# A change to a kernel

A Trainium2 kernel in Tile for eight cores. Each change is traced through the code before it is run; then its result is given, and at the end why.

## The inputs

From the reference program:

~~~python
kernel_name = 'mk_sandwich_d2_jaxref_r4_243eb2'
~~~

The reference program's inputs, by name, type and shape, before any split over the cores:

~~~text
L0_attn_hidden_states: bfloat16 [2, 1024, 512]
L0_attn_Wq: bfloat16 [512, 512]
L0_attn_Wk: bfloat16 [512, 512]
L0_attn_Wv: bfloat16 [512, 512]
L0_attn_Wo: bfloat16 [512, 512]
L0_ffn_w_gate: bfloat16 [2048, 512]
L0_ffn_w_up: bfloat16 [2048, 512]
L0_ffn_w_down: bfloat16 [512, 2048]
L1_attn_q_a_w: bfloat16 [384, 512]
L1_attn_q_a_ln_w: bfloat16 [384]
L1_attn_q_b_w: bfloat16 [3072, 384]
L1_attn_kv_a_w: bfloat16 [192, 512]
L1_attn_kv_a_ln_w: bfloat16 [128]
L1_attn_kv_b_w: bfloat16 [4096, 128]
L1_attn_o_w: bfloat16 [512, 2048]
L1_ffn_w_gate_up: bfloat16 [4096, 512]
L1_ffn_w_proj: bfloat16 [512, 2048]
~~~

## The kernel

This version passes the check below.

~~~python
import math
import ml_dtypes
import numpy as np
import concourse.bass as bass
from concourse import mybir
BF = mybir.dt.bfloat16
F32 = mybir.dt.float32
I32 = mybir.dt.int32
ALU = mybir.AluOpType
ACTF = mybir.ActivationFunctionType
AX = mybir.AxisListType
ALL8 = ("core_a", "core_b", "hbm")
GROUPS = [list(range(8))]
def input_shard_spec():
    return {
        "L0_ffn_w_gate": (ALL8, None),
        "L0_ffn_w_up": (ALL8, None),
        "L0_ffn_w_down": (None, ALL8),
        "L1_attn_q_b_w": (ALL8, None),
        "L1_attn_kv_b_w": (ALL8, None),
        "L1_attn_o_w": (None, ALL8),
        "L1_ffn_w_gate_up": (ALL8, None),
        "L1_ffn_w_proj": (None, ALL8),
    }
def _bf(a):
    return np.ascontiguousarray(a, dtype=np.float32).astype(ml_dtypes.bfloat16)
def _rope(dim):
    inv = 1.0 / 10000.0 ** (np.arange(0, dim, 2, dtype=np.float32) / dim)
    fr = np.outer(np.arange(1024, dtype=np.float32), inv)
    emb = np.concatenate([fr, fr], -1)
    return np.cos(emb), np.sin(emb)
def _rot_lhsT(dim):
    m = np.zeros((128, 128), np.float32)
    for p in range(128):
        d, base = p % dim, p - p % dim
        if d < dim // 2:
            m[base + d + dim // 2, p] = -1.0
        else:
            m[base + d - dim // 2, p] = 1.0
    return m
def _own_tokens(c):
    return np.array([128 * k + 16 * c + r for k in range(8) for r in range(16)])
def _tables():
    p = np.arange(128)
    c0, s0 = _rope(32)
    t0 = np.zeros((8, 128, 2, 128), np.float32)
    for c in range(8):
        tok = 128 * c + np.arange(128)
        t0[c, :, 0, :] = c0[tok][:, p % 32].T
        t0[c, :, 1, :] = s0[tok][:, p % 32].T
    c1, s1 = _rope(64)
    t1 = np.zeros((8, 128, 2 * 256 + 2 * 64 + 16), np.float32)
    for c in range(8):
        tok = _own_tokens(c)
        ct, st = c1[tok][:, p % 64].T, s1[tok][:, p % 64].T
        t1[c, :, 0:128], t1[c, :, 128:256] = ct, ct
        t1[c, :, 256:384], t1[c, :, 384:512] = st, st
        t1[c, :, 512:576] = c1[tok]
        sn = s1[tok].copy()
        sn[:, :32] *= -1.0
        t1[c, :, 576:640] = sn
        t1[c, :, 640:656] = -30000.0 * (p[:, None] > (16 * c + np.arange(16))[None, :])
    tri = -30000.0 * (p[:, None] > p[None, :])
    const = np.concatenate([np.eye(128), _rot_lhsT(32), _rot_lhsT(64), tri], axis=1)
    return _bf(t0), _bf(t1), _bf(const)
def kernel(tc, ins, outs):
    from contextlib import ExitStack
    nc = tc.nc
    with ExitStack() as es:
        E = mybir.EngineType
        es.enter_context(tc.manual_schedule(engines={E.PE, E.Activation, E.DVE, E.Pool, E.SP}))
        _body(tc, nc, ins, outs[0], es)
def _body(tc, nc, ins, out, es):
    from contextlib import ExitStack
    x_in = ins["L0_attn_hidden_states"]
    t0_np, t1_np, const_np = _tables()
    t0_d = nc.inline_tensor(t0_np, name="rope0")
    t1_d = nc.inline_tensor(t1_np, name="rope1")
    const_d = nc.inline_tensor(const_np, name="consts")
    V, A, P, T = nc.vector, nc.scalar, nc.gpsimd, nc.tensor
    top = es.enter_context(tc.sbuf_pool(name="top", bufs=1))
    st = es.enter_context(tc.sbuf_pool(name="st", bufs=2))
    pp = es.enter_context(tc.psum_pool(name="pp", bufs=2))
    def tl(shape, dt, name, pool=None):
        return (pool or top).tile(shape, dt, name=name)
    def psA(shape, dt=F32):
        return pp.tile(shape, dt, name="psA", tag="A")
    def psB(shape, dt=F32):
        return pp.tile(shape, dt, name="psB", tag="B")
    def psF(shape, dt=F32):
        return pp.tile(shape, dt, name="psF", tag="F")
    ffp = [tl([128, 8, 512], BF, "ff%d" % i) for i in range(6)]
    qabs = [tl([128, 8, 512], BF, "qabs%d" % h) for h in range(2)]
    qpe = tl([128, 8, 384], BF, "qpe")
    ckv_b = [tl([128, 8, 2, 128], BF, "ckv%d" % b) for b in range(2)]
    xres = [tl([128, 512], F32, "xres%d" % b) for b in range(2)]
    const = tl([128, 512], BF, "const")
    ident, rot32, rot64, tri = (const[:, i * 128:(i + 1) * 128] for i in range(4))
    t1 = tl([128, 656], BF, "t1")
    ones = tl([128, 128], BF, "ones")
    aT = tl([128, 4, 576], BF, "aT")
    q_send = [tl([128, 384], BF, "q_send%d" % h) for h in range(2)]
    qpe_send = tl([128, 384], BF, "qpe_send")
    wov_send = [tl([128, 512], BF, "wov_send%d" % h) for h in range(2)]
    ckv_send = [tl([128, 2, 128], BF, "ckv_send%d" % b) for b in range(2)]
    lnw = tl([128, 4], BF, "lnw")
    lnwf = tl([128, 4], F32, "lnwf")
    warm = tl([128, 512], BF, "warm")
    l0 = ExitStack()
    L0 = l0.enter_context(tc.sbuf_pool(name="L0", bufs=1))
    xbf = tl([128, 2, 512], BF, "xbf", L0)
    t0 = tl([128, 2, 128], BF, "t0", L0)
    q_all = tl([128, 8, 128], BF, "q_all", L0)
    k_all = tl([128, 8, 128], BF, "k_all", L0)
    v_all = tl([128, 8, 128], BF, "v_all", L0)
    vpad = [tl([128, 8, 128], BF, "vpad%d" % u, L0) for u in range(4)]
    at_send = tl([128, 8, 128], BF, "at_send", L0)
    at_all = tl([128, 8, 128], BF, "at_all", L0)
    f0_send = [tl([128, 512], BF, "f0_send%d" % i, L0) for i in range(6)]
    nat_f1 = tl([128, 3072], BF, "nat_f1")
    l0a = ExitStack()
    L0a = l0a.enter_context(tc.sbuf_pool(name="L0a", bufs=1))
    nat_w = {n: tl([128, 4, 512], BF, "nat_" + n, L0a) for n in "kqv"}
    wT = {n: tl([128, 4, 512], BF, "wT_" + n, L0a) for n in "kqv"}
    x0 = tl([128, 2, 512], BF, "x0", L0a)
    qk_send = {n: tl([128, 8, 128], BF, n + "_send", L0a) for n in "kq"}
    v_send = tl([128, 8, 128], BF, "v_send", L0a)
    nat_g = tl([128, 2, 512], BF, "nat_g", L0a)
    nat_u = tl([128, 2, 512], BF, "nat_u", L0a)
    nat_d = tl([128, 4, 256], BF, "nat_d", L0a)
    pid = nc.sync.partition_id()
    SP, AQ = nc.sync.dma_start, nc.scalar.dma_start
    wv = {n: ins["L0_attn_W" + n].rearrange("(a p) h -> p a h", p=128) for n in "kqvo"}
    xv = x_in.rearrange("b (c p) h -> c p b h", c=8)
    AQ(out=nat_w["k"][:], in_=wv["k"])
    AQ(out=const[:], in_=const_d[:, :])
    SP(out=x0[:], in_=xv[bass.ds(pid, 1)].rearrange("o p b h -> (o p) b h"))
    AQ(out=nat_w["q"][:], in_=wv["q"])
    SP(out=t0[:], in_=t0_d[bass.ds(pid, 1)].rearrange("o p a t -> (o p) a t"))
    SP(out=nat_w["v"][:], in_=wv["v"])
    SP(out=nat_g[:], in_=ins["L0_ffn_w_gate"].rearrange("(a p) h -> p a h", p=128))
    SP(out=nat_u[:], in_=ins["L0_ffn_w_up"].rearrange("(a p) h -> p a h", p=128))
    SP(out=nat_d[:], in_=ins["L0_ffn_w_down"].rearrange("(a p) h -> p a h", p=128))
    V.memset(warm[:], 0.0)
    scr = st.tile([128, 8], F32, name="scr")
    A.activation(out=scr[:, 0:1], in_=warm[:, 0:1], func=ACTF.Exp)
    wps = psB([128, 512])
    for _ in range(14):
        T.matmul(wps[:], lhsT=warm[:, 0:128], rhs=warm[:], start=True, stop=True)
    mhalf = tl([128, 2], F32, "mhalf")
    P.memset(mhalf[:], -0.5)
    P.memset(ones[:], 1.0)
    def rstd_of(var, eps, scale=1.0, n=1):
        r = st.tile([128, 2 * n], F32, name="rstd%d" % n, bufs=4)
        v, y = r[:, 0:n], r[:, n:2 * n]
        if isinstance(eps, float):
            P.tensor_scalar(out=v, in0=var, scalar1=scale, scalar2=eps, op0=ALU.mult, op1=ALU.add)
        else:
            P.tensor_tensor(out=v, in0=var, in1=eps, op=ALU.add)
        P.tensor_tensor(out=y, in0=v, in1=mhalf[:, 0:n], op=ALU.pow)
        return y
    def stats(src, mv):
        s = st.tile([128, 6], F32, name="bns", bufs=4)
        V.bn_stats(out=s[:], in_=src)
        V.bn_aggr(out=mv, in_=s[:])
    def ln_stats(src, eps=1e-5):
        mv = st.tile([128, 2], F32, name="mv", bufs=4)
        stats(src, mv[:])
        return mv[:, 0:1], rstd_of(mv[:, 1:2], eps)
    def ln_apply(dst, src, m, r):
        V.tensor_scalar(out=dst, in0=src, scalar1=m, scalar2=r, op0=ALU.subtract, op1=ALU.mult)
    def residual(b, psum, src, dst):
        m, r = ln_stats(psum)
        yield
        V.scalar_tensor_tensor(out=dst, in0=psum, scalar=r, in1=src, op0=ALU.mult, op1=ALU.add)
        m2, r2 = ln_stats(dst)
        yield
        xn_b[b] = st.tile([128, 512], BF, name="xn")
        ln_apply(xn_b[b][:], dst, m2, r2)
        yield
        mr = st.tile([128, 1], F32, name="mr")
        V.tensor_scalar(out=mr[:], in0=m, scalar1=r, scalar2=-1.0, op0=ALU.mult, op1=ALU.mult)
        A.activation(out=dst, in_=dst, func=ACTF.Identity, bias=mr[:])
    chains = []
    def tick(n=1):
        for _ in range(n):
            if chains:
                try:
                    next(chains[0])
                except StopIteration:
                    chains.pop(0)
    wo_y, xn_b, xT_b = {}, {}, {}
    def transp(xn, name, eng=None):
        xT = st.tile([128, 4, 128], BF, name=name)
        ps = psF([128, 4, 128], BF)
        for kt in range(4):
            T.transpose(out=ps[:, kt, :], in_=xn[:, kt * 128:(kt + 1) * 128], identity=ident)
        cp(eng or A, xT[:], ps[:])
        return xT
    def cp(eng, dst, src):
        if eng is A:
            A.copy(out=dst, in_=src)
        else:
            eng.tensor_copy(out=dst, in_=src)
    cc1_cm = tc.collective(
        replica_groups=GROUPS,
        shared_outs=[k_all[:], q_all[:], v_all[:], at_all[:]] + [t[:] for t in ffp] + [qabs[0][:, :, 0:384], qabs[1][:, :, 0:384], qpe[:]] + [t[:] for t in ckv_b],
        sems=16)
    cc1 = cc1_cm.__enter__()
    def bcast(cc, i, dst, src, a2a=False):
        if a2a:
            cc.remote_dma_broadcast_einops(dst, src, remote_sem=cc.sems[i], rearrange="R p S f -> S p R f")
        else:
            cc.remote_dma_broadcast_einops(dst, src, remote_sem=cc.sems[i], repeat="R p f -> S p R f")
        cc.wait_inc(cc.sems[i], 16, acquire=[dst])
    def w_transpose(n, engs):
        for hf in range(2):
            ps = psF([128, 4, 2, 128], BF)
            for a in range(2):
                for kt in range(4):
                    T.transpose(out=ps[:, kt, a, :], in_=nat_w[n][:, 2 * hf + a, kt * 128:(kt + 1) * 128], identity=ident)
            cp(engs[hf], wT[n][:, :, hf * 256:hf * 256 + 256].rearrange("p k (a f) -> p k a f", a=2), ps[:])
    w_transpose("k", (A, A))
    w_transpose("q", (A, A))
    mv0 = st.tile([128, 2, 2], F32, name="mv0")
    for b in range(2):
        stats(x0[:, b, :], mv0[:, b, :])
    r0 = rstd_of(mv0[:, :, 1], 1e-5, 1.0, 2)
    xT0 = []
    xn0 = [st.tile([128, 512], BF, name="xn") for b in range(2)]
    for b in range(2):
        ln_apply(xn0[b][:], x0[:, b, :], mv0[:, b, 0:1], r0[:, b:b + 1])
    w_transpose("v", (A, A))
    for b in range(2):
        xT0.append(transp(xn0[b], "xT", V))
    for u in range(4):
        P.memset(vpad[u][:], 0.0)
        c = (64 if u < 2 else 0) + 32 * (u % 2)
        P.memset(vpad[u][:, :, c:c + 32], 1.0)
    def qk_mm(n):
        ps = psA([128, 8, 128])
        for S in range(8):
            for kt in range(4):
                for b in range(2):
                    T.matmul(ps[64 * b:64 * b + 64, S, :], lhsT=wT[n][:, kt, S * 64:S * 64 + 64],
                             rhs=xT0[b][:, kt, :], start=kt == 0, stop=kt == 3)
        return ps
    def qk_ab(ps):
        ab = []
        for hf in range(2):
            raw = st.tile([128, 4, 128], BF, name="qk_raw")
            cp(A, raw[:], ps[:, 4 * hf:4 * hf + 4, :])
            t = st.tile([128, 2, 4, 128], BF, name="qk_ab", tag="w2a", bufs=4)
            for i in range(2):
                V.tensor_tensor(out=t[:, i], in0=raw[:], in1=t0[:, i:i + 1, :].to_broadcast([128, 4, 128]), op=ALU.mult)
            ab.append(t)
        return ab
    def qk_rope(n, ab):
        for hf in range(2):
            ps2 = psB([128, 4, 128])
            for i, m in enumerate((ident, rot32)):
                T.matmul(ps2[:], lhsT=m, rhs=ab[hf][:, i], start=i == 0, stop=i == 1)
            cp(V if hf else A, qk_send[n][:, 4 * hf:4 * hf + 4, :], ps2[:])
    def v_proj(b):
        ps = psB([128, 512])
        for kt in range(4):
            T.matmul(ps[:], lhsT=xT0[b][:, kt, :], rhs=wT["v"][:, kt, :], start=kt == 0, stop=kt == 3)
        cp(A if b else V, v_send[:, :, b * 64:b * 64 + 64], ps[:].rearrange("p (s f) -> p s f", s=8))
    pk = qk_mm("k")
    abk = qk_ab(pk)
    pq = qk_mm("q")
    abq = qk_ab(pq)
    qk_rope("k", abk)
    bcast(cc1, 0, k_all[:], qk_send["k"][:], a2a=True)
    qk_rope("q", abq)
    bcast(cc1, 1, q_all[:], qk_send["q"][:], a2a=True)
    for b in range(2):
        v_proj(b)
    bcast(cc1, 2, v_all[:], v_send[:], a2a=True)
    for a in range(2):
        ps = psF([128, 2, 4, 128], BF)
        for i, w in enumerate((nat_g, nat_u)):
            for kt in range(4):
                T.transpose(out=ps[:, i, kt, :], in_=w[:, a, kt * 128:(kt + 1) * 128], identity=ident)
        for i in range(2):
            cp(A if i else V, f0_send[2 * a + i][:].rearrange("p (k f) -> p k f", k=4), ps[:, i])
    ps = psF([128, 2, 4, 128], BF)
    for i in range(2):
        for a in range(4):
            T.transpose(out=ps[:, i, a, :], in_=nat_d[:, a, i * 128:(i + 1) * 128], identity=ident)
    for i in range(2):
        cp(A if i else V, f0_send[4 + i][:].rearrange("p (k f) -> p k f", k=4), ps[:, i])
    for i in range(4):
        bcast(cc1, 3 + i, ffp[i][:], f0_send[i][:])
    l0a.close()
    L0b = l0.enter_context(tc.sbuf_pool(name="L0b", bufs=1, reuse_waits="tile"))
    kpad = [tl([128, 1024], BF, "kpad%d" % u, L0b) for u in range(4)]
    nat_w["o"] = tl([128, 4, 512], BF, "nat_o4", L0b)
    wo2 = tl([128, 8, 512], BF, "wo2", L0b)
    nat_qb = tl([128, 2, 384], BF, "nat_qb", L0b)
    nat_qp = tl([128, 384], BF, "nat_qp", L0b)
    nat_kb = tl([128, 4, 128], BF, "nat_kb", L0b)
    nat_o = tl([128, 4, 256], BF, "nat_o", L0b)
    nat_qa = tl([128, 4, 512], BF, "nat_qa", L0b)
    nat_kva = tl([64, 512], BF, "nat_kva", L0b)
    for u in range(4):
        (V if u < 2 else P).memset(kpad[u][:], 0.0)
    SP(out=nat_w["o"][:], in_=wv["o"])
    SP(out=lnw[:, 0:3], in_=ins["L1_attn_q_a_ln_w"].rearrange("(a p) -> p a", p=128))
    SP(out=lnw[:, 3:4], in_=ins["L1_attn_kv_a_ln_w"].rearrange("(a p) -> p a", p=128))
    xs = x_in.rearrange("b (k c r) h -> c b k r h", k=8, c=8)
    for b in range(2):
        SP(out=xbf[:, b, :], in_=xs[bass.ds(pid, 1), b].rearrange("o k r h -> (o k) r h"))
    qb = ins["L1_attn_q_b_w"].rearrange("(h d) f -> d h f", h=2)
    SP(out=nat_qb[:], in_=qb[0:128])
    for h in range(2):
        SP(out=nat_qp[64 * h:64 * h + 64, :], in_=ins["L1_attn_q_b_w"][192 * h + 128:192 * h + 192, :])
    SP(out=nat_kb[:], in_=ins["L1_attn_kv_b_w"].rearrange("(a p) f -> p a f", p=128))
    SP(out=nat_qa[:, 0:3, :], in_=ins["L1_attn_q_a_w"].rearrange("(a p) f -> p a f", p=128))
    SP(out=nat_qa[:, 3, :], in_=ins["L1_attn_kv_a_w"][0:128, :])
    SP(out=nat_kva[:], in_=ins["L1_attn_kv_a_w"][128:192, :])
    SP(out=nat_o[:], in_=ins["L1_attn_o_w"].rearrange("(a p) f -> p a f", p=128))
    SP(out=t1[:], in_=t1_d[bass.ds(pid, 1)].rearrange("o p f -> (o p) f"))
    SP(out=nat_f1[:, 0:2048].rearrange("p (a h) -> p a h", a=4), in_=ins["L1_ffn_w_gate_up"].rearrange("(a p) h -> p a h", p=128))
    SP(out=nat_f1[:, 2048:3072].rearrange("p (a h) -> p a h", a=4), in_=ins["L1_ffn_w_proj"].rearrange("(a p) h -> p a h", p=128))
    defer = []
    def late(eng, dst, src):
        defer.append(lambda: cp(eng, dst, src))
    def flush():
        while defer:
            defer.pop(0)()
    def side_wo(q):
        ps = psF([128, 2, 4, 128], BF)
        for i in range(2):
            for a in range(4):
                R = 2 * q + i
                for d in range(2):
                    T.transpose(out=ps[64 * d:64 * d + 64, i, a, :], in_=nat_w["o"][:, a, 64 * R:64 * R + 64], identity=ident)
        late(V, wo2[:, 2 * q:2 * q + 2, :].rearrange("p r (a f) -> p r a f", a=4), ps[:])
    def side_qa(a):
        ps = psF([128, 4, 128], BF)
        for kt in range(4):
            T.transpose(out=ps[:, kt, :], in_=nat_qa[:, a, kt * 128:(kt + 1) * 128], identity=ident)
        late(V, aT[:, :, a * 128:(a + 1) * 128], ps[:])
    def side_kva():
        ps = psF([128, 4, 64], BF)
        for kt in range(4):
            T.transpose(out=ps[:, kt, :], in_=nat_kva[:, kt * 128:(kt + 1) * 128], identity=ident[0:64, 0:64])
        late(V, aT[:, :, 512:576], ps[:])
    def side_qp():
        ps = psF([128, 3, 128], BF)
        for kt in range(3):
            T.transpose(out=ps[:, kt, :], in_=nat_qp[:, kt * 128:(kt + 1) * 128], identity=ident)
        defer.append(lambda: V.tensor_tensor(out=qpe_send[:].rearrange("p (k f) -> p k f", k=3), in0=ps[:],
                        in1=lnwf[:, 0:3].unsqueeze(2).to_broadcast([128, 3, 128]), op=ALU.mult))
    def side_qabs(h):
        ps = psF([128, 3, 128])
        for kt in range(3):
            T.matmul(ps[:, kt, :], lhsT=nat_qb[:, h, kt * 128:(kt + 1) * 128], rhs=nat_kb[:, 2 * h, :], start=True, stop=True)
        defer.append(lambda: V.tensor_tensor(out=q_send[h][:].rearrange("p (k f) -> p k f", k=3), in0=ps[:],
                     in1=lnwf[:, 0:3].unsqueeze(2).to_broadcast([128, 3, 128]), op=ALU.mult))
    oT = {}
    def side_oT(h):
        ps = psF([128, 4, 128], BF)
        for a in range(4):
            T.transpose(out=ps[:, a, :], in_=nat_o[:, a, h * 128:(h + 1) * 128], identity=ident)
        oT[h] = st.tile([128, 4, 128], BF, name="oT")
        late(V, oT[h][:], ps[:])
    def side_wov(h):
        ps = psF([128, 512])
        T.matmul(ps[:], lhsT=nat_kb[:, 2 * h + 1, :], rhs=oT[h][:], start=True, stop=True)
        defer.append(lambda: V.tensor_scalar(out=wov_send[h][:], in0=ps[:], scalar1=lnwf[:, 3:4], scalar2=None, op0=ALU.mult))
    qsum = tl([128, 48], F32, "qsum")
    qscl = tl([128, 3, 48], BF, "qscl")
    def quant_sum(i):
        V.tensor_reduce(out=qsum[:, 8 * i:8 * i + 8], in_=nat_f1[:, 512 * i:512 * i + 512].rearrange("p (g e) -> p g e", e=64),
                        axis=AX.X, op=ALU.add, apply_absolute_value=True)
    def quant_scale():
        V.tensor_scalar(out=qscl[:, 0], in0=qsum[:], scalar1=1.0 / 64.0, scalar2=1e-8, op0=ALU.mult, op1=ALU.max)
        for k, f in ((1, 0.5), (2, -0.5)):
            V.tensor_scalar(out=qscl[:, k], in0=qscl[:, 0], scalar1=f, scalar2=None, op0=ALU.mult)
    def quant(i):
        g3 = nat_f1[:, 512 * i:512 * i + 512].rearrange("p (g e) -> p g e", e=64)
        qa = st.tile([128, 2, 8, 64], BF, name="qq", tag="w2a", bufs=4)
        bc = lambda k: qscl[:, k, 8 * i:8 * i + 8].unsqueeze(2).to_broadcast([128, 8, 64])
        V.tensor_tensor(out=qa[:, 0], in0=g3, in1=bc(1), op=ALU.is_gt)
        V.tensor_tensor(out=qa[:, 1], in0=g3, in1=bc(2), op=ALU.is_lt)
        P.tensor_tensor(out=qa[:, 0], in0=qa[:, 0], in1=qa[:, 1], op=ALU.subtract)
        P.tensor_tensor(out=g3, in0=qa[:, 0], in1=bc(0), op=ALU.mult)
    def f1_tr(i):
        ps = psF([128, 4, 128], BF)
        for kt in range(4):
            if i < 4:
                src = nat_f1[:, i * 512 + kt * 128:i * 512 + kt * 128 + 128]
            else:
                src = nat_f1[:, 2048 + kt * 256 + (i - 4) * 128:2048 + kt * 256 + (i - 4) * 128 + 128]
            T.transpose(out=ps[:, kt, :], in_=src, identity=ident)
        cp(A, f1_send[i][:].rearrange("p (k f) -> p k f", k=4), ps[:])
    side = []
    def fill(n=1):
        for _ in range(n):
            if side:
                side.pop(0)()
    sc0 = 1.0 / math.sqrt(32.0)
    def kv_pad(u):
        V.tensor_copy(out=kpad[u][32 * u:32 * u + 32, :].rearrange("p (r f) -> p r f", r=8), in_=k_all[32 * u:32 * u + 32, :, :])
        c = (0 if u < 2 else 64) + 32 * (u % 2)
        V.tensor_copy(out=vpad[u][:, :, c:c + 32], in_=v_all[:, :, 32 * u:32 * u + 32])
    for u in range(2):
        kv_pad(u)
    steps = [(b, c, j) for b in range(2) for c in range(2) for j in range(4 * c + 4)]
    s_t, p_t, o_t = {}, {}, {}
    def qk0(i):
        b, c, j = steps[i]
        q0 = max(512 * c, 128 * j)
        w = 512 * c + 512 - q0
        s_t[i] = psA([128, 2, 512])
        for h in range(2):
            T.matmul(s_t[i][:, h, 0:w], lhsT=kpad[2 * b + h][:, j * 128:(j + 1) * 128],
                     rhs=q_all[:, q0 // 128:4 * c + 4, :], start=True, stop=j < 4 * c)
            if j >= 4 * c:
                T.matmul(s_t[i][:, h, 0:128], lhsT=ident, rhs=tri, start=False, stop=True)
    def exp0(i):
        b, c, j = steps[i]
        w = min(512, 512 * c + 512 - 128 * j)
        p_t[i] = st.tile([128, 2, 512], BF, name="pT", tag="pT", bufs=3)
        A.activation(out=p_t[i][:, :, 0:w], in_=s_t[i][:, :, 0:w], func=ACTF.Exp, scale=sc0)
    def pv0(i):
        b, c, j = steps[i]
        w = min(512, 512 * c + 512 - 128 * j)
        if j == 0:
            o_t[b, c] = psB([128, 512])
        o_ps = o_t[b, c]
        for h in range(2):
            T.matmul(o_ps[:, 512 - w:512], lhsT=vpad[2 * b + h][:, j, :], rhs=p_t[i][:, h, 0:w],
                     start=(j == 0 and h == 0), stop=(j == 4 * c + 3 and h == 1))
    def norm0(b, c, k, n=1):
        n0, d0 = (0, 64) if b == 0 else (64, 0)
        o_ps = o_t[b, c]
        rc = st.tile([128, 128 * n], F32, name="rc%d" % n)
        V.reciprocal(out=rc[d0:d0 + 64, :], in_=o_ps[d0:d0 + 64, k * 128:(k + n) * 128])
        V.tensor_tensor(out=at_send[n0:n0 + 64, :, 64 * c + 16 * k:64 * c + 16 * (k + n)].rearrange("p c (k r) -> p k c r", k=n),
                        in0=o_ps[n0:n0 + 64, k * 128:(k + n) * 128].rearrange("p (k c r) -> p k c r", k=n, c=8),
                        in1=rc[d0:d0 + 64, :].rearrange("p (k c r) -> p k c r", k=n, c=8), op=ALU.mult)
    def wo_mm(b):
        wo_y[b] = psF([128, 512])
        for R in range(8):
            T.matmul(wo_y[b][:], lhsT=at_all[64 * b:64 * b + 64, R, :], rhs=wo2[64 * b:64 * b + 64, R, :], start=R == 0, stop=R == 7)
        chains.append(residual(b, wo_y[b][:], xbf[:, b, :], xres[b][:]))
    def send_at(b):
        bcast(cc1, 9 + b, at_all[64 * b:64 * b + 64], at_send[64 * b:64 * b + 64], a2a=True)
    side += [lambda q=q: side_wo(q) for q in range(4)]
    side += [lambda a=a: side_qa(a) for a in range(4)] + [side_kva, side_qp]
    side += [lambda h=h: side_qabs(h) for h in range(2)]
    for h in range(2):
        side += [lambda h=h: side_oT(h), lambda h=h: side_wov(h)]
    qk0(0)
    qk0(1)
    todo = {2: lambda: kv_pad(2), 3: lambda: kv_pad(3), 19: lambda: wo_mm(0)}
    norms = []
    V.tensor_copy(out=lnwf[:], in_=lnw[:])
    for i, (b, c, j) in enumerate(steps):
        exp0(i)
        flush()
        if i + 2 < len(steps):
            qk0(i + 2)
        if i > 3 and i != 19:
            fill()
        if i in todo:
            todo[i]()
        pv0(i)
        if norms:
            norm0(*norms.pop(0))
        else:
            tick()
        if i == 15:
            send_at(0)
            for k in range(4, 6):
                bcast(cc1, 3 + k, ffp[k][:], f0_send[k][:])
        if j == 4 * c + 3:
            norms += [(b, c, k) for k in range(4)]
    flush()
    tick(9)
    xT_b[0] = transp(xn_b[0], "xT", V)
    rest = side[:]
    side[:] = [lambda a=a: norm0(*a) for a in norms] + [lambda: send_at(1)]
    hT = {}
    def gu_steps(b, gw, uw):
        def step(g):
            ps = psA([128, 2, 4, 128])
            for i, w in enumerate((gw, uw)):
                for e in range(4):
                    for kt in range(4):
                        T.matmul(ps[:, i, e, :], lhsT=w(g, e, kt), rhs=xT_b[b][:, kt, :], start=kt == 0, stop=kt == 3)
            sg = st.tile([128, 4, 128], BF, name="sg", tag="sg", bufs=2)
            A.activation(out=sg[:], in_=ps[:, 0], func=ACTF.Silu)
            hT[b, g] = st.tile([128, 4, 128], BF, name="hT%d" % g)
            V.tensor_tensor(out=hT[b, g][:], in0=sg[:], in1=ps[:, 1], op=ALU.mult)
        return step
    def gu(b, gw, uw, post=None):
        f = gu_steps(b, gw, uw)
        for g in range(4):
            f(g)
            if post:
                post(b, g)
            fill()
            tick()
    def down(b, dw):
        y = psB([128, 512])
        for g in range(4):
            for e in range(4):
                T.matmul(y[:], lhsT=hT[b, g][:, e, :], rhs=dw(g, e), start=g + e == 0, stop=g + e == 6)
        return y
    f0g = lambda g, e, kt: ffp[2 * (g // 2)][:, 4 * (g % 2) + e, kt * 128:kt * 128 + 128]
    f0u = lambda g, e, kt: ffp[2 * (g // 2) + 1][:, 4 * (g % 2) + e, kt * 128:kt * 128 + 128]
    f0d = lambda g, e: ffp[4 + g // 2][:, 4 * (g % 2) + e, :]
    qaT, ql, qr, kn_b, qn_b = {}, {}, {}, {}, {}
    Q = [lambda i=i: quant_sum(i) for i in range(6)] + [quant_scale] + [lambda i=i: quant(i) for i in range(6)]
    f = gu_steps(0, f0g, f0u)
    fill(1)
    for g in range(4):
        f(g)
        fill(2)
        if g > 1:
            for _ in range(3):
                Q.pop(0)()
    while rest:
        rest.pop(0)()
        flush()
    for h in range(2):
        bcast(cc1, 11 + h, qabs[h][:, :, 0:384], q_send[h][:])
    bcast(cc1, 13, qpe[:], qpe_send[:])
    wo_mm(1)
    tick()
    y0 = down(0, f0d)
    Q.pop(0)()
    tick()
    Q.pop(0)()
    tick()
    chains.append(residual(0, y0[:], xres[0][:], xres[0][:]))
    xT_b[1] = transp(xn_b[1], "xT", A)
    tick()
    l0.close()
    L1 = es.enter_context(tc.sbuf_pool(name="L1", bufs=1, reuse_waits="tile"))
    wov = [tl([128, 8, 512], BF, "wov%d" % h, L1) for h in range(2)]
    for b in range(2):
        qaT[b] = tl([128, 3, 128], BF, "qaT%d" % b, L1)
        ql[b] = tl([128, 16, 128], BF, "ql%d" % b, L1)
        qr[b] = tl([128, 8, 128], BF, "qr%d" % b, L1)
    kc = [tl([128, 1024], BF, "kc%d" % b, L1) for b in range(2)]
    kp = [[tl([128, 1024], BF, "kp%d%d" % (b, g), L1) for g in range(2)] for b in range(2)]
    for b in range(2):
        for g in range(2):
            P.memset(kp[b][g][64 - 64 * g:128 - 64 * g, :], 0.0)
    f1_send = [tl([128, 512], BF, "f1_send%d" % i, L1) for i in range(6)]
    ckn = [tl([128, 8, 128], BF, "ckn%d" % b, L1) for b in range(2)]
    latn = [tl([128, 16, 128], BF, "latn%d" % b, L1) for b in range(2)]
    yout = [tl([128, 512], BF, "yout%d" % b, L1) for b in range(2)]
    y_all = qabs
    side += Q
    gu(1, f0g, f0u)
    tick(9)
    def kv_pre(b):
        pk = psA([128, 192])
        for kt in range(4):
            T.matmul(pk[:], lhsT=xT_b[b][:, kt, :], rhs=aT[:, kt, 384:576], start=kt == 0, stop=kt == 3)
        return pk
    def q_pre(b):
        pq = psA([128, 384])
        for kt in range(4):
            T.matmul(pq[:], lhsT=xT_b[b][:, kt, :], rhs=aT[:, kt, 0:384], start=kt == 0, stop=kt == 3)
        return pq
    def kv_norm(b, pk):
        sq = st.tile([128, 384], F32, name="sq", tag="w2a", bufs=4)
        ss = st.tile([128, 1], F32, name="ss")
        A.activation(out=sq[:, 0:128], in_=pk[:, 0:128], func=ACTF.Square, accum_out=ss[:])
        kp = st.tile([128, 2, 64], F32, name="kpr")
        V.tensor_tensor(out=kp[:, 0], in0=pk[:, 128:192], in1=t1[:, 512:576], op=ALU.mult)
        V.tensor_tensor(out=kp[:, 1, 0:32], in0=pk[:, 160:192], in1=t1[:, 576:608], op=ALU.mult)
        V.tensor_tensor(out=kp[:, 1, 32:64], in0=pk[:, 128:160], in1=t1[:, 608:640], op=ALU.mult)
        kn = st.tile([128, 256], BF, name="kn")
        V.tensor_tensor(out=kn[:, 128:256].rearrange("p (d f) -> p d f", d=2), in0=kp[:, 0:1].to_broadcast([128, 2, 64]),
                        in1=kp[:, 1:2].to_broadcast([128, 2, 64]), op=ALU.add)
        r1 = rstd_of(ss[:], 1e-6, 1.0 / 128.0)
        V.tensor_scalar(out=kn[:, 0:128], in0=pk[:, 0:128], scalar1=r1, scalar2=None, op0=ALU.mult)
        kn_b[b] = kn
    def q_norm(b, pq):
        sq = st.tile([128, 384], F32, name="sq", tag="w2a", bufs=4)
        ss = st.tile([128, 1], F32, name="ss")
        A.activation(out=sq[:], in_=pq[:], func=ACTF.Square, accum_out=ss[:])
        r2 = rstd_of(ss[:], 1e-6, 1.0 / 384.0)
        qn = st.tile([128, 384], BF, name="qn")
        V.tensor_scalar(out=qn[:], in0=pq[:], scalar1=r2, scalar2=None, op0=ALU.mult)
        qn_b[b] = qn
    def kv_send(b):
        ps = psF([128, 2, 128], BF)
        for i in range(2):
            T.transpose(out=ps[:, i, :], in_=kn_b[b][:, i * 128:(i + 1) * 128], identity=ident)
        A.copy(out=ckv_send[b][:], in_=ps[:])
        bcast(cc1, 14 + b, ckv_b[b][:].rearrange("p r a f -> p r (a f)"), ckv_send[b][:].rearrange("p a f -> p (a f)"))
    def q_T(b):
        ps = psF([128, 3, 128], BF)
        for i in range(3):
            T.transpose(out=ps[:, i, :], in_=qn_b[b][:, i * 128:(i + 1) * 128], identity=ident)
        A.copy(out=qaT[b][:], in_=ps[:])
    def q_lat(b, g):
        ps = psA([128, 8, 128])
        for e in range(8):
            h = 8 * g + e
            for kt in range(3):
                T.matmul(ps[:, e, :], lhsT=qabs[h % 2][:, h // 2, kt * 128:kt * 128 + 128], rhs=qaT[b][:, kt, :], start=kt == 0, stop=kt == 2)
        A.activation(out=ql[b][:, 8 * g:8 * g + 8, :], in_=ps[:], func=ACTF.Copy, scale=lnwf[:, 3:4])
    qab = {}
    def q_pe(b, g):
        ps = psB([128, 4, 128])
        for e in range(4):
            for kt in range(3):
                T.matmul(ps[:, e, :], lhsT=qpe[:, 4 * g + e, kt * 128:kt * 128 + 128], rhs=qaT[b][:, kt, :], start=kt == 0, stop=kt == 2)
        ab = st.tile([128, 2, 4, 128], BF, name="qp_ab", tag="w2a", bufs=4)
        for d in range(2):
            V.tensor_tensor(out=ab[:, d], in0=ps[:], in1=t1[:, 256 * d:256 * d + 128].unsqueeze(1).to_broadcast([128, 4, 128]), op=ALU.mult)
        qab[b, g] = ab
    def q_rope(b, g):
        ps2 = psB([128, 4, 128])
        for d, m in enumerate((ident, rot64)):
            T.matmul(ps2[:], lhsT=m, rhs=qab[b, g][:, d], start=d == 0, stop=d == 1)
        A.copy(out=qr[b][:, 4 * g:4 * g + 4, :], in_=ps2[:])
    def k_sort(b):
        src = ckv_b[b][:].rearrange("p r a (k t) -> p a k r t", k=8)
        kk = lambda t: t.rearrange("p (k r t) -> p k r t", k=8, r=8)
        V.tensor_copy(out=kk(kc[b][:]), in_=src[:, 0])
        V.tensor_copy(out=kk(kp[b][0][0:64]), in_=src[0:64, 1])
        cp(A if b == 0 else P, kk(kp[b][1][64:128]), src[64:128, 1])
    def k_nat(b):
        ps = psF([128, 8, 128], BF)
        for j in range(8):
            T.transpose(out=ps[:, j, :], in_=kc[b][:, 128 * j:128 * j + 128], identity=ident)
        V.tensor_copy(out=ckn[b][:], in_=ps[:])
    xT_b[0] = transp(xn_b[0], "xT", A)
    pk = kv_pre(0)
    kv_norm(0, pk)
    pq = q_pre(0)
    q_norm(0, pq)
    y1 = down(1, f0d)
    fill(10)
    kv_send(0)
    q_T(0)
    chains.append(residual(1, y1[:], xres[1][:], xres[1][:]))
    tick()
    for g in range(2):
        q_pe(0, g)
        tick()
        q_lat(0, g)
        tick()
    tick(9)
    xT_b[1] = transp(xn_b[1], "xT", A)
    pk = kv_pre(1)
    kv_norm(1, pk)
    pq = q_pre(1)
    q_norm(1, pq)
    for g in range(2):
        q_rope(0, g)
    for i in range(6):
        f1_tr(i)
    kv_send(1)
    cc1_cm.__exit__(None, None, None)
    cc2_cm = tc.collective(replica_groups=GROUPS, shared_outs=[t[:] for t in wov] + [t[:] for t in ffp], sems=8)
    cc2 = cc2_cm.__enter__()
    for h in range(2):
        bcast(cc2, h, wov[h][:], wov_send[h][:])
    for i in range(6):
        bcast(cc2, 2 + i, ffp[i][:], f1_send[i][:])
    cc2_cm.__exit__(None, None, None)
    sc1 = 192.0 ** -0.5
    steps1 = [(b, hf, j) for b in range(2) for hf in range(2) for j in range(8)]
    s1, p1, lat, acc, rl = {}, {}, {}, {}, {}
    def qk1(i):
        b, hf, j = steps1[i]
        q0 = 16 * j
        s1[i] = psA([128, 2, 4, 128])
        kt_ = lambda a: (kc[b], kp[b][0], kp[b][1])[a][:, 128 * j:128 * j + 128]
        for g in range(2):
            qlv = ql[b][:, 8 * hf:8 * hf + 8, q0:128].rearrange("p (m s) f -> p s m f", s=2)[:, g]
            T.matmul(s1[i][:, g, :, q0:128], lhsT=kt_(0), rhs=qlv, start=True, stop=False)
        for g in range(2):
            T.matmul(s1[i][:, g, :, q0:q0 + 16], lhsT=ident, rhs=t1[:, 640:656].unsqueeze(1).to_broadcast([128, 4, 16]), start=False, stop=False)
        for g in range(2):
            T.matmul(s1[i][:, g, :, q0:128], lhsT=kt_(1 + g), rhs=qr[b][:, 4 * hf:4 * hf + 4, q0:128], start=False, stop=True)
    def exp1(i):
        b, hf, j = steps1[i]
        q0 = 16 * j
        if j == 0:
            acc[b, hf] = st.tile([128, 8, 128], BF, name="acc", tag="w2a", bufs=4)
            p = acc[b, hf]
        else:
            p = st.tile([128, 8, 128], BF, name="pT1", tag="pT", bufs=3)
        p1[i] = p
        A.activation(out=p[:, :, q0:128], in_=s1[i][:, :, :, q0:128].rearrange("p g m f -> p (g m) f"), func=ACTF.Exp, scale=sc1)
    def pv1(i):
        b, hf, j = steps1[i]
        q0 = 16 * j
        if j == 0:
            lat[b, hf] = [psB([128, 4, 128]) for _ in range(2)]
        for g in range(2):
            T.matmul(lat[b, hf][g][:, :, q0:128], lhsT=ckn[b][:, j, :], rhs=p1[i][:, 4 * g:4 * g + 4, q0:128], start=j == 0, stop=j == 7)
        if j:
            a = acc[b, hf]
            V.tensor_tensor(out=a[:, :, q0:128], in0=a[:, :, q0:128], in1=p1[i][:, :, q0:128], op=ALU.add)
    lsb = {}
    def lat_out(b, hf):
        t = st.tile([128, 2, 4, 128], BF, name="latsb", tag="w2a", bufs=4)
        V.tensor_copy(out=t[:, 0], in_=lat[b, hf][0][:])
        V.tensor_copy(out=t[:, 1], in_=lat[b, hf][1][:])
        lsb[b, hf] = t
    def l_sum(b, hf):
        ps = psF([128, 8])
        for i in range(8):
            T.matmul(ps[:, i:i + 1], lhsT=acc[b, hf][:, i, :], rhs=ones[:, 0:1], start=True, stop=True)
        r = st.tile([128, 8], F32, name="rl")
        V.reciprocal(out=r[:], in_=ps[:])
        rb = st.tile([128, 8], BF, name="rlb")
        V.tensor_copy(out=rb[:], in_=r[:])
        rl[b, hf] = rb
    def l_bc(b, hf, g):
        ps = psF([128, 4, 128])
        for m in range(4):
            i = 4 * g + m
            T.matmul(ps[:, m, :], lhsT=rl[b, hf][:, i:i + 1].to_broadcast([128, 128]), rhs=ident, start=True, stop=True)
        V.tensor_tensor(out=latn[b][:, 8 * hf:8 * hf + 8, :].rearrange("p (m s) f -> p s m f", s=2)[:, g],
                        in0=lsb[b, hf][:, g], in1=ps[:], op=ALU.mult)
    y_o = {}
    def o_proj(b):
        y_o[b] = psF([128, 512])
        for h in range(16):
            T.matmul(y_o[b][:], lhsT=latn[b][:, h, :], rhs=wov[h % 2][:, h // 2, :], start=h == 0, stop=h == 15)
    side.clear()
    side += [lambda: q_T(1)]
    side += [lambda g=g: q_pe(1, g) for g in range(2)]
    k_sort(0)
    k_nat(0)
    q_T(1)
    for g in range(2):
        q_pe(1, g)
        q_lat(1, g)
    for g in range(2):
        q_rope(1, g)
    qk1(0)
    qk1(1)
    cc3_cm = tc.collective(replica_groups=GROUPS, shared_outs=[t[:] for t in y_all], sems=2)
    cc3 = cc3_cm.__enter__()
    for i, (b, hf, j) in enumerate(steps1):
        exp1(i)
        flush()
        if i + 2 < len(steps1):
            qk1(i + 2)
        pv1(i)
        if i == 4:
            k_sort(1)
        if i == 6:
            k_nat(1)
        if j == 7:
            lat_out(b, hf)
        pb, ph = ((b, 0) if hf else (b - 1, 1))
        if pb >= 0:
            if j == 0:
                l_sum(pb, ph)
            if j in (1, 2):
                l_bc(pb, ph, j - 1)
        if (b, hf) == (1, 0) and j == 4:
            o_proj(0)
            chains.append(residual(0, y_o[0][:], xres[0][:], xres[0][:]))
        tick()
        if (b, hf) == (1, 1) and j == 5:
            xT_b[0] = transp(xn_b[0], "xT")
    f1g = lambda g, e, kt: ffp[g][:, e, kt * 128:kt * 128 + 128]
    f1u = lambda g, e, kt: ffp[g][:, 4 + e, kt * 128:kt * 128 + 128]
    f1d = lambda g, e: ffp[4 + g % 2][:, (4 * e + g) // 2, :]
    side.clear()
    side += [lambda: l_sum(1, 1), lambda: l_bc(1, 1, 0), lambda: l_bc(1, 1, 1)]
    s2t = {}
    def square(b, g):
        s2t[b, g] = st.tile([128, 4, 128], BF, name="s2", tag="w2a", bufs=4)
        P.tensor_tensor(out=s2t[b, g][:], in0=hT[b, g][:], in1=hT[b, g][:], op=ALU.mult)
    def ssq_mm(b):
        ps = psF([128, 1])
        for g in range(4):
            for e in range(4):
                T.matmul(ps[:], lhsT=s2t[b, g][:, e, :], rhs=ones[:, 0:1], start=g + e == 0, stop=g + e == 6)
        ev = st.tile([128, 1], F32, name="ev")
        V.tensor_scalar(out=ev[:], in0=ps[:], scalar1=1e-5 / 2048.0, scalar2=1e-5 * float(np.finfo(np.float32).eps), op0=ALU.mult, op1=ALU.add)
        return ev
    gu(0, f1g, f1u, square)
    o_proj(1)
    chains.append(residual(1, y_o[1][:], xres[1][:], xres[1][:]))
    tick()
    def final(b, y, ev):
        m, r = ln_stats(y[:], ev[:])
        yield
        mr = st.tile([128, 1], F32, name="mr")
        t = st.tile([128, 512], F32, name="yt", tag="pT", bufs=3)
        V.tensor_tensor(out=mr[:], in0=m, in1=r, op=ALU.mult)
        V.scalar_tensor_tensor(out=t[:], in0=y[:], scalar=r, in1=xres[b][:], op0=ALU.mult, op1=ALU.add)
        V.tensor_scalar(out=yout[b][:], in0=t[:], scalar1=mr[:], scalar2=None, op0=ALU.subtract)
        bcast(cc3, b, y_all[b][:], yout[b][:])
    def store(b):
        ov = out[b].rearrange("(k c r) h -> c k r h", k=8, c=8)
        for R in range(8):
            (nc.sync if R % 2 else nc.scalar).dma_start(out=ov[R], in_=y_all[b][:, R, :])
    yd0 = down(0, f1d)
    tick(9)
    ev0 = ssq_mm(0)
    xT_b[1] = transp(xn_b[1], "xT", V)
    chains.append(final(0, yd0, ev0))
    gu(1, f1g, f1u, square)
    yd1 = down(1, f1d)
    ev1 = ssq_mm(1)
    chains.append(final(1, yd1, ev1))
    tick(9)
    cc3_cm.__exit__(None, None, None)
    store(0)
    store(1)
~~~

## The check

Each version is built for the chip and then run in the instruction-level simulator with its race detector on. The run must end, and the outputs must be finite and agree with the reference within bounds. A version can fail by a data race, a semaphore race, a deadlock, NaN or inf, wrong values, a read of memory that it has not written, or a refusal by the build. The simulator fills memory that was never written with NaN and refuses most reads of bytes that still belong to an earlier tile. Tile gives a tile its slot at its first write; tiles of one tag take their slots in the order in which the code first writes them, while other ready work may be reordered; a deadlock over slots is found when the kernel is built.

## Change 1, to the kernel above

~~~diff
--- before.py
+++ after.py
@@ -169,7 +169,7 @@
         return mv[:, 0:1], rstd_of(mv[:, 1:2], eps)
     def ln_apply(dst, src, m, r):
         V.tensor_scalar(out=dst, in0=src, scalar1=m, scalar2=r, op0=ALU.subtract, op1=ALU.mult)
-    def residual(b, psum, src, dst):
+    def residual(b, psum, src, dst, fix=A):
         m, r = ln_stats(psum)
         yield
         V.scalar_tensor_tensor(out=dst, in0=psum, scalar=r, in1=src, op0=ALU.mult, op1=ALU.add)
@@ -179,8 +179,12 @@
         ln_apply(xn_b[b][:], dst, m2, r2)
         yield
         mr = st.tile([128, 1], F32, name="mr")
-        V.tensor_scalar(out=mr[:], in0=m, scalar1=r, scalar2=-1.0, op0=ALU.mult, op1=ALU.mult)
-        A.activation(out=dst, in_=dst, func=ACTF.Identity, bias=mr[:])
+        if fix is A:
+            V.tensor_scalar(out=mr[:], in0=m, scalar1=r, scalar2=-1.0, op0=ALU.mult, op1=ALU.mult)
+            A.activation(out=dst, in_=dst, func=ACTF.Identity, bias=mr[:])
+        else:
+            P.tensor_tensor(out=mr[:], in0=m, in1=r, op=ALU.mult)
+            P.tensor_scalar(out=dst, in0=dst, scalar1=mr[:], scalar2=None, op0=ALU.subtract)
     chains = []
     def tick(n=1):
         for _ in range(n):
@@ -296,7 +300,8 @@
     L0b = l0.enter_context(tc.sbuf_pool(name="L0b", bufs=1, reuse_waits="tile"))
     kpad = [tl([128, 1024], BF, "kpad%d" % u, L0b) for u in range(4)]
     nat_w["o"] = tl([128, 4, 512], BF, "nat_o4", L0b)
-    wo2 = tl([128, 8, 512], BF, "wo2", L0b)
+    wo2 = tl([128, 4, 512], BF, "wo2", L0b)
+    cat = [tl([128, 4, 128], BF, "cat%d" % b, L0b) for b in range(2)]
     nat_qb = tl([128, 2, 384], BF, "nat_qb", L0b)
     nat_qp = tl([128, 384], BF, "nat_qp", L0b)
     nat_kb = tl([128, 4, 128], BF, "nat_kb", L0b)
@@ -333,9 +338,7 @@
         ps = psF([128, 2, 4, 128], BF)
         for i in range(2):
             for a in range(4):
-                R = 2 * q + i
-                for d in range(2):
-                    T.transpose(out=ps[64 * d:64 * d + 64, i, a, :], in_=nat_w["o"][:, a, 64 * R:64 * R + 64], identity=ident)
+                T.transpose(out=ps[:, i, a, :], in_=nat_w["o"][:, a, 256 * q + 128 * i:256 * q + 128 * i + 128], identity=ident)
         late(V, wo2[:, 2 * q:2 * q + 2, :].rearrange("p r (a f) -> p r a f", a=4), ps[:])
     def side_qa(a):
         ps = psF([128, 4, 128], BF)
@@ -395,7 +398,7 @@
             else:
                 src = nat_f1[:, 2048 + kt * 256 + (i - 4) * 128:2048 + kt * 256 + (i - 4) * 128 + 128]
             T.transpose(out=ps[:, kt, :], in_=src, identity=ident)
-        cp(A, f1_send[i][:].rearrange("p (k f) -> p k f", k=4), ps[:])
+        cp(V, f1_send[i][:].rearrange("p (k f) -> p k f", k=4), ps[:])
     side = []
     def fill(n=1):
         for _ in range(n):
@@ -443,15 +446,18 @@
                         in0=o_ps[n0:n0 + 64, k * 128:(k + n) * 128].rearrange("p (k c r) -> p k c r", k=n, c=8),
                         in1=rc[d0:d0 + 64, :].rearrange("p (k c r) -> p k c r", k=n, c=8), op=ALU.mult)
     def wo_mm(b):
+        av = at_all[64 * b:64 * b + 64].rearrange("p (m s) f -> p s m f", s=2)
+        for d in range(2):
+            V.tensor_copy(out=cat[b][64 * d:64 * d + 64], in_=av[:, d])
         wo_y[b] = psF([128, 512])
-        for R in range(8):
-            T.matmul(wo_y[b][:], lhsT=at_all[64 * b:64 * b + 64, R, :], rhs=wo2[64 * b:64 * b + 64, R, :], start=R == 0, stop=R == 7)
+        for m in range(4):
+            T.matmul(wo_y[b][:], lhsT=cat[b][:, m, :], rhs=wo2[:, m, :], start=m == 0, stop=m == 3)
         chains.append(residual(b, wo_y[b][:], xbf[:, b, :], xres[b][:]))
     def send_at(b):
         bcast(cc1, 9 + b, at_all[64 * b:64 * b + 64], at_send[64 * b:64 * b + 64], a2a=True)
-    side += [lambda q=q: side_wo(q) for q in range(4)]
-    side += [lambda a=a: side_qa(a) for a in range(4)] + [side_kva, side_qp]
+    side += [lambda q=q: side_wo(q) for q in range(2)] + [side_qp]
     side += [lambda h=h: side_qabs(h) for h in range(2)]
+    side += [side_kva] + [lambda a=a: side_qa(a) for a in (3, 0, 1, 2)]
     for h in range(2):
         side += [lambda h=h: side_oT(h), lambda h=h: side_wov(h)]
     qk0(0)
@@ -464,7 +470,7 @@
         flush()
         if i + 2 < len(steps):
             qk0(i + 2)
-        if i > 3 and i != 19:
+        if i > 3 and i != 19 and len(side) > 4:
             fill()
         if i in todo:
             todo[i]()
@@ -503,8 +509,8 @@
             f(g)
             if post:
                 post(b, g)
+            tick()
             fill()
-            tick()
     def down(b, dw):
         y = psB([128, 512])
         for g in range(4):
@@ -515,28 +521,24 @@
     f0u = lambda g, e, kt: ffp[2 * (g // 2) + 1][:, 4 * (g % 2) + e, kt * 128:kt * 128 + 128]
     f0d = lambda g, e: ffp[4 + g // 2][:, 4 * (g % 2) + e, :]
     qaT, ql, qr, kn_b, qn_b = {}, {}, {}, {}, {}
-    Q = [lambda i=i: quant_sum(i) for i in range(6)] + [quant_scale] + [lambda i=i: quant(i) for i in range(6)]
     f = gu_steps(0, f0g, f0u)
     fill(1)
     for g in range(4):
         f(g)
         fill(2)
-        if g > 1:
-            for _ in range(3):
-                Q.pop(0)()
+    wo_mm(1)
+    tick()
+    tick()
+    tick()
+    y0 = down(0, f0d)
+    tick(9)
     while rest:
         rest.pop(0)()
-        flush()
+        if len(rest) % 2 == 0:
+            flush()
     for h in range(2):
         bcast(cc1, 11 + h, qabs[h][:, :, 0:384], q_send[h][:])
     bcast(cc1, 13, qpe[:], qpe_send[:])
-    wo_mm(1)
-    tick()
-    y0 = down(0, f0d)
-    Q.pop(0)()
-    tick()
-    Q.pop(0)()
-    tick()
     chains.append(residual(0, y0[:], xres[0][:], xres[0][:]))
     xT_b[1] = transp(xn_b[1], "xT", A)
     tick()
@@ -549,15 +551,12 @@
         qr[b] = tl([128, 8, 128], BF, "qr%d" % b, L1)
     kc = [tl([128, 1024], BF, "kc%d" % b, L1) for b in range(2)]
     kp = [[tl([128, 1024], BF, "kp%d%d" % (b, g), L1) for g in range(2)] for b in range(2)]
-    for b in range(2):
-        for g in range(2):
-            P.memset(kp[b][g][64 - 64 * g:128 - 64 * g, :], 0.0)
     f1_send = [tl([128, 512], BF, "f1_send%d" % i, L1) for i in range(6)]
     ckn = [tl([128, 8, 128], BF, "ckn%d" % b, L1) for b in range(2)]
     latn = [tl([128, 16, 128], BF, "latn%d" % b, L1) for b in range(2)]
     yout = [tl([128, 512], BF, "yout%d" % b, L1) for b in range(2)]
     y_all = qabs
-    side += Q
+    side += [lambda b=b, g=g: P.memset(kp[b][g][64 - 64 * g:128 - 64 * g, :], 0.0) for b in range(2) for g in range(2)]
     gu(1, f0g, f0u)
     tick(9)
     def kv_pre(b):
@@ -643,6 +642,8 @@
     q_norm(0, pq)
     y1 = down(1, f0d)
     fill(10)
+    for i in range(3):
+        quant_sum(i)
     kv_send(0)
     q_T(0)
     chains.append(residual(1, y1[:], xres[1][:], xres[1][:]))
@@ -658,19 +659,16 @@
     kv_norm(1, pk)
     pq = q_pre(1)
     q_norm(1, pq)
+    for i in range(3, 6):
+        quant_sum(i)
     for g in range(2):
         q_rope(0, g)
-    for i in range(6):
-        f1_tr(i)
     kv_send(1)
     cc1_cm.__exit__(None, None, None)
     cc2_cm = tc.collective(replica_groups=GROUPS, shared_outs=[t[:] for t in wov] + [t[:] for t in ffp], sems=8)
     cc2 = cc2_cm.__enter__()
     for h in range(2):
         bcast(cc2, h, wov[h][:], wov_send[h][:])
-    for i in range(6):
-        bcast(cc2, 2 + i, ffp[i][:], f1_send[i][:])
-    cc2_cm.__exit__(None, None, None)
     sc1 = 192.0 ** -0.5
     steps1 = [(b, hf, j) for b in range(2) for hf in range(2) for j in range(8)]
     s1, p1, lat, acc, rl = {}, {}, {}, {}, {}
@@ -738,6 +736,7 @@
     side += [lambda g=g: q_pe(1, g) for g in range(2)]
     k_sort(0)
     k_nat(0)
+    quant_scale()
     q_T(1)
     for g in range(2):
         q_pe(1, g)
@@ -746,14 +745,21 @@
         q_rope(1, g)
     qk1(0)
     qk1(1)
-    cc3_cm = tc.collective(replica_groups=GROUPS, shared_outs=[t[:] for t in y_all], sems=2)
-    cc3 = cc3_cm.__enter__()
     for i, (b, hf, j) in enumerate(steps1):
         exp1(i)
         flush()
         if i + 2 < len(steps1):
             qk1(i + 2)
         pv1(i)
+        if i % 4 == 2 and i // 4 < 6:
+            quant(i // 4)
+        if i % 4 == 1 and 1 <= i // 4 < 7:
+            f1_tr(i // 4 - 1)
+            bcast(cc2, i // 4 + 1, ffp[i // 4 - 1][:], f1_send[i // 4 - 1][:])
+        if i == 26:
+            cc2_cm.__exit__(None, None, None)
+            cc3_cm = tc.collective(replica_groups=GROUPS, shared_outs=[t[:] for t in y_all], sems=2)
+            cc3 = cc3_cm.__enter__()
         if i == 4:
             k_sort(1)
         if i == 6:
@@ -768,7 +774,7 @@
                 l_bc(pb, ph, j - 1)
         if (b, hf) == (1, 0) and j == 4:
             o_proj(0)
-            chains.append(residual(0, y_o[0][:], xres[0][:], xres[0][:]))
+            chains.append(residual(0, y_o[0][:], xres[0][:], xres[0][:], P))
         tick()
         if (b, hf) == (1, 1) and j == 5:
             xT_b[0] = transp(xn_b[0], "xT")
~~~

### Trace

1. Hunks in diff order:
   - `residual` gains `fix`, with a Pool branch writing `mr` and `dst` in SBUF.
   - `wo2` goes from 8 to 4 blocks, and `cat0`/`cat1` are added in L0b.
   - `side_wo` transposes 128 columns at a time.
   - `f1_tr` copies on V.
   - `wo_mm` gathers into `cat` and runs four K=128 matmuls.
   - The `side` list is reordered, and `fill` in the attention loop runs only while `len(side) > 4`.
   - `gu` swaps `tick` and `fill`.
   - The layer-0 tail moves `wo_mm(1)` and `down` ahead of `rest`, which is flushed every second pop.
   - The `kp` memsets move into `side`.
   - `quant_sum`, `quant_scale`, `quant`, `f1_tr` and the `cc2` broadcasts are spread over later code; `cc3` opens at i == 26.
   - `residual(0, y_o[0]...)` uses P.

2. Pool branch of `residual`. `P.tensor_tensor(out=mr[:], in0=m, in1=r, op=ALU.mult)` reads `mv` and `rstd`, both SBUF. The next line subtracts m·r from `dst`, which equals the old addition of -m·r. `dst` is `xres`, in SBUF, and no PSUM operand reaches Pool, which the Trainium skill forbids. It closes.

3. Output projection weights. Does the new layout pair the right rows? Row p of block m = 2q + i holds column 128m + p of `nat_w["o"]`, so R = 2m + p // 64. In `wo_mm`, `av[:, d]` is `at_all[64b.., 2m + d, :]`, and it lands in `cat` rows 64d to 64d + 63. Row 64d + r therefore matches R = 2m + d. For m = 0 these are R = 0 and 1; for m = 3, R = 6 and 7. All 128 rows of `cat` are written before the matmul. `wo2` falls from 8192 to 4096 bytes per partition while the two `cat` tiles add 2048, so L0b shrinks. It closes.

4. Side list count. `side` now holds 2 + 1 + 2 + 1 + 4 + 4 = 14 entries. The loop has 24 steps. `fill()` pops at i = 4 through 13, ten entries, leaving exactly four: `side_oT(0)`, `side_wov(0)`, `side_oT(1)`, `side_wov(1)`. The list is built by `side += [lambda h=h: side_oT(h), lambda h=h: side_wov(h)]` inside `for h`, so they alternate. The two `side_wo` entries go at i = 4 and 5, ahead of `wo_mm(0)` at 19. `lnwf` is written before the loop, ahead of every reader. `rest = side[:]` takes the four.

5. Layer-0 tail. The new `side` has four norms and `send_at(1)`, five entries. `fill(1)` and four `fill(2)` calls offer nine pops, so `send_at(1)` precedes `wo_mm(1)`. Three ticks carry residual 1 to its third yield, and `tick(9)` finishes it, so `xn_b[1]` exists before `transp`. The `psF` of `wo_y[1]` has its last reader before `rest` begins. It closes.

6. Flush inside `rest`. Is each deferred copy emitted before its reader? The lines are `rest.pop(0)()` and `if len(rest) % 2 == 0:` then `flush()`.
   - First trip: `side_oT(0)` transposes into `psF`, makes the fresh tile `oT[0] = st.tile(...)`, and only queues `late(V, oT[h][:], ps[:])`. Length is 3, so there is no flush.
   - Second trip: `side_wov(0)` issues `T.matmul(ps[:], lhsT=nat_kb[:, 2 * h + 1, :], rhs=oT[h][:], ...)`. Nothing has written `oT[0]`; its copy still sits in `defer`. Length is 2, and `flush` now emits the copy and then the scaling into `wov_send[0]`.
   - Third and fourth trips repeat this with h = 1: length 1 gives no flush, and length 0 flushes after the matmul.

   Could an earlier flush supply the copy? The one after the attention loop ran before `side_oT` was called. Could dependency tracking move the copy ahead? It orders accesses as traced, and here the read is traced first, so the copy can only become a write after that read. The matmul reads a tile with no first write and hence no slot of its own.

7. The earlier version flushed after every pop, and its 19 fills emptied all 16 entries within the loop, with `flush()` at each following step. `oT` was always written first there. The fault in step 6 is therefore new, and it occurs on every schedule.

8. `kp` memsets. Four entries are in `side` when `gu(1, ...)` runs, with one `fill` per g, so all four are emitted before `k_sort`. They cover the halves that `k_sort` leaves unwritten. It closes.

9. Quantisation order. `quant_sum(0..2)` and `quant_sum(3..5)` precede `quant_scale()`. `quant(k)` runs at i = 2, 6, 10, 14, 18, 22, and `f1_tr(k)` at i = 5, 9, 13, 17, 21, 25. Blocks 0 to 3 read only their own 512 columns, so they close. `f1_tr(4)` reads `2048 + kt * 256`; with kt = 2 and 3 it covers columns 2560–2687 and 2816–2943. Those belong to `quant(5)`, which writes 2560–3071 at i = 22, after the transpose at i = 21. Half of that send buffer carries unquantised weights. This is a second fault, one of finite values, met later.

10. Collectives. `bcast(cc2, i // 4 + 1, ...)` uses semaphores 2 through 7 at i = 5 through 25, within `sems=8`, and 0 and 1 are taken by `wov`. The exit at i = 26 comes after the last one. `cc3` shares `qabs`, last read by `q_lat(1, g)` before the loop. It closes.

11. Tag `w2a`, four slots. Does `acc` get a slot at i = 8? The first-write order is acc, qq0, qq1, latsb, acc. Old acc is live until `l_sum` and latsb until `l_bc`, but both qq tiles have had their last reader traced by then. If slots come from a free pool, one is available. Strict rotation would make `exp1(8)` wait on `l_sum`, which PE issues after `pv1(8)`. The printed lines do not settle the slot choice, so nothing is claimed from it.

12. Weighing. Step 6 is certain and lies in layer 0, ahead of the quantisation slip in step 9; the slot question in step 11 is unsettled. The matmul in `side_wov(0)` reads `oT[0]` before any write. The forecast is a failure by a read of memory never written.

Verdict before the run: it reads memory that it has not written, or goes out of bounds (chance of passing: 3 in 100).

### Result

The version read memory that it had not written, or went out of bounds.

~~~text
concourse.bass_interp.WorkerFailure: Worker process crashed during simulation: 1 (exit code 1), 2 (exit code 1), 3 (exit code 1), 4 (exit code 1), 5 (exit code 1), 6 (exit code 1), 7 (exit code 1), 8 (exit code 1)
Worker 1 raised RuntimeError: Attempt to read data for sbuf tensor oT_1130 (id: 163) accessed memory that's uninitialized
(The other workers' errors are in this exception's `raised`, and on stderr.)
~~~

## Trying a fix

Step 6 of the trace found it: Worker 1's oT_1130, likely `oT[0]`, is read by `side_wov(0)` before its deferred copy. The repair flushes after every pop. Step 9's second slip, `f1_tr(4)` ahead of `quant(5)`, is mended by quantising block 5 at i = 20.

~~~diff
--- before.py
+++ after.py
@@ -535,6 +535,5 @@
     while rest:
         rest.pop(0)()
-        if len(rest) % 2 == 0:
-            flush()
+        flush()
     for h in range(2):
         bcast(cc1, 11 + h, qabs[h][:, :, 0:384], q_send[h][:])
@@ -752,5 +751,5 @@
             qk1(i + 2)
         pv1(i)
-        if i % 4 == 2 and i // 4 < 6:
+        if i in (2, 6, 10, 14, 18, 20):
             quant(i // 4)
         if i % 4 == 1 and 1 <= i // 4 < 7:
~~~

Each `oT` copy now precedes its matmul. `quant` still takes blocks 0 to 5, as 20 // 4 = 5, and both projection blocks are quantised before i = 21. At i = 20 tag `w2a` holds one `acc` and the last two `qq` tiles, within four slots. The open risk is the slot choice for `acc` at i = 8: strict rotation would deadlock, a free pool would not. A free pool is the likelier. Chance of passing: 82 in 100.

The patched version passed the check.

The pass confirms that the patched program runs to the end with values in bounds; it was not run on a chip. It cures the read rather than quieting it, and gives up the flush after every second pop and the even spacing of `quant(5)`. A direct `cp` in `side_oT` would mend the first fault, and `f1_tr(4)` after i = 22 the second. Neither hunk was tested alone, so the second is not proven by a run.

## Why change 1 failed

The rule that decides is from the code: a deferred copy must be flushed before its reader is issued, since a later write cannot supply a read traced earlier. The version before the change held to it with a flush between any two entries.

On a chip (not run) the matmul would take whatever bytes stand there, and `wov_send` would be wrong: the order is wrong in the program itself.

The trace in hindsight. The forecast before the first run was right, by the real cause: step 6 decided it, and step 7 named the old protection. The second fault in step 9 stands on recount, and the patched version does not have it. The failing run ended before its effect could show, so that effect is not run. Step 11 left slot choice open. The patched version first writes `acc`, two `qq` tiles, `latsb` and `acc` in that same order and passed, so no deadlock arises there. Step 4's counts, 14 entries and ten pops, hold.

To carry over. When a change alters how often deferred copies are flushed, or moves their entries to another loop, pop the list by hand and check that each copy is emitted before the first reader of its destination, since the order of the list can decide it.
